# A change to a kernel

A Trainium2 kernel in raw Bass. Each change is traced through the code before it is run; then its result is given, and at the end why.

## The inputs

From the reference program:

~~~python
kernel_name = 'mk_conv_preact_d2_conv_nchw512_6dc32e'
_drawn_inputs = setup_inputs
def setup_inputs(seed: int = 0):
    np.random.seed(seed)
    _w = jnp.asarray
    def _rec_inputs():
        import jax
        import jax.numpy as jnp
        _gk = jax.random.key(seed)
        x = -9.26e-05 + 0.9999 * jax.random.normal(jax.random.fold_in(_gk, 1), (32, 512, 48, 48), jnp.float32)
        return x
    x = _rec_inputs()
    def _L0_conv_setup():
        import jax, jax.numpy as jnp
        import numpy as np
        K = 3
        M = 4
        key = jax.random.key(seed)
        ks = jax.random.split(key, 10)
        N, C, H, W = (32, 512, 48, 48)
        Cm = C // M
        P = 512
        sc = 0.05
        x = jax.random.normal(ks[0], (N, C, H, W), jnp.float32)
        Wc = jax.random.normal(ks[1], (Cm, C), jnp.float32) * sc
        bc = jax.random.normal(ks[2], (Cm,), jnp.float32) * sc
        Wkk = jax.random.normal(ks[3], (K * K,), jnp.float32) * sc
        bkk = jax.random.normal(ks[4], (K * K,), jnp.float32) * sc
        Wck = jax.random.normal(ks[5], (Cm, 2), jnp.float32) * sc
        bck = jax.random.normal(ks[6], (Cm,), jnp.float32) * sc
        b_ad = jax.random.normal(ks[7], (Cm,), jnp.float32) * sc
        Wf = jax.random.normal(ks[8], (P, Cm), jnp.float32) * sc
        bf = jax.random.normal(ks[9], (P,), jnp.float32) * sc
        return {'x': x, 'Wc': Wc, 'bc': bc, 'Wkk': Wkk, 'bkk': bkk, 'Wck': Wck, 'bck': bck, 'b_ad': b_ad, 'Wf': Wf, 'bf': bf}
    _L0_conv_all = _L0_conv_setup()
    _L0_conv_in = {k: v for k, v in _L0_conv_all.items() if k in ('Wc', 'bc', 'Wkk', 'bkk', 'Wck', 'bck', 'b_ad', 'Wf', 'bf', )}
    del _L0_conv_all
    def _L1_conv_setup():
        import jax, jax.numpy as jnp
        import numpy as np
        key = jax.random.key(seed)
        k1, k2 = jax.random.split(key)
        B, Cin, Cout, K, H, W = (32, 16, 16, 3, 256, 256)
        x = jax.random.normal(k1, (1, B * Cin, H, W), dtype=jnp.float32)
        kernels = jax.random.normal(k2, (B * Cout, Cin, K, K), dtype=jnp.float32)
        return {'x': x, 'kernels': kernels, 'batch_size': B}
    _L1_conv_all = _L1_conv_setup()
    _L1_conv_in = {k: v for k, v in _L1_conv_all.items() if k in ('kernels', )}
    del _L1_conv_all
    return {
        "x": x,
        "L0_conv_Wc": _L0_conv_in["Wc"],
        "L0_conv_bc": _L0_conv_in["bc"],
        "L0_conv_Wkk": _L0_conv_in["Wkk"],
        "L0_conv_bkk": _L0_conv_in["bkk"],
        "L0_conv_Wck": _L0_conv_in["Wck"],
        "L0_conv_bck": _L0_conv_in["bck"],
        "L0_conv_b_ad": _L0_conv_in["b_ad"],
        "L0_conv_Wf": _L0_conv_in["Wf"],
        "L0_conv_bf": _L0_conv_in["bf"],
        "L1_conv_kernels": _L1_conv_in["kernels"],
    }
def setup_inputs(seed=0):
    import zlib
    import numpy as np
    out = dict(_drawn_inputs(seed))
    spreads = {}
    factors = {'L0_conv_bc': 8.0,
     'L0_conv_Wkk': 64.0,
     'L0_conv_bkk': 27.782,
     'L0_conv_b_ad': 44.279,
     'L0_conv_bf': 24.515}
    for name, (base, spread) in spreads.items():
        noise = np.random.default_rng([zlib.crc32(name.encode()), seed]).standard_normal(out[name].shape)
        drawn = base * np.exp(spread * noise) if base else spread * noise
        out[name] = jnp.asarray(drawn.astype(out[name].dtype))
    for name, factor in factors.items():
        out[name] = (out[name] * factor).astype(out[name].dtype)
    return out
~~~

## The kernel

This version passes the check below. Parts that the changes do not touch are left out, as marked.

~~~python
from contextlib import ExitStack
import concourse.bass as bass
from concourse import mybir
F32 = mybir.dt.float32
F32R = mybir.dt.float32r
F16 = mybir.dt.float16
ALU = mybir.AluOpType
ACT = mybir.ActivationFunctionType
AX = mybir.AxisListType
P = 128
N, C, H, W = 32, 512, 48, 48
Q = C // P
PX = H * W
CM = 128
TAPS = 9
GC = 16
GQ = P // GC
G = C // GC
OR_ = 6
IR = OR_ + 2
NB = H // OR_
M6 = OR_ * GC
BW = NB * W
ROW = 512
AT = 64
TILES = [(0, 10), (10, 10), (20, 10), (30, 10), (40, 8)]
NT = len(TILES)
MAXW = 480
EPS = 1e-5
XSCALE = 256.0
WSCALE = 8192.0
XS_RING, HL_RING, U_RING = 5, 4, 2
C_BANKS = 3
X_SLOTS = 7
X1_SLOTS = 1
T_SLOTS = 3
T_SLOT = [0, 1, 2, 0]
UNITS = NT * Q
CUNITS = Q * OR_
PAIRS = G // 2
PER_CHUNK = PAIRS // Q
EARLY = {3: (0, 1), 4: (2, 3)}
EARLY_GROUPS = 4
AHEAD = XS_RING
C_AT = {0: 0, 4: 1, 8: 2, 11: 3}
ROOT_FIRST = 6
SCALES_LAST = 14
ROOT_LAST = 29
GATES_EARLY = 3
DYN_EARLY = 4
C_AT_FIRST = {0: 0, 1: 1, 2: 2, 3: 3}
C_AT_LAST = {0: 0, 2: 1, 4: 2, 6: 3}
CELL = 16
BANDS = H // CELL
BAND = CELL * W
HALF = BAND // 2
STATS_IN_B = (1, 2, 3)
STATS_LATE = (0,)
SQUARE_AFTER = {6: 0, 14: 1, 22: 2}
SQUARE_AFTER_LAST = {5: 0, 9: 1, 13: 2, 17: 3}
SUMS_LAST = 7
MEANS_LAST = 8
GROUP_STATS_LAST = 10
SPREAD_LAST = 12
ROOT_AFTER = 23
GATES_AFTER = 27
DYN_HIGH_AFTER = 29
SECOND_ROOT_AT = 0
SPREAD_AFTER = 0
SCALES_BEFORE = 2
MOMENTS_AT = {3: (0, 0), 4: (0, 1)}
MAXIMA_AT = {5: 0}
PREP_MEANS_AT = 6
GROUP_MEAN_AFTER = 7
PREP_VARIANCES_AT = 8
GROUP_VARIANCE_AFTER = 9
PREP_SCALED_AT = 10
KERNEL_INPUTS_AFTER = 11
KERNELS_AFTER = 12
X1_SUMS_AT = 12
X_HIGH_AFTER = {27: (0, 1), 29: (2, 3), 31: (4,)}
DYN_LOW_AT = 13
X_LOW_AT = {13: (0, 1), 14: (2, 3), 15: (4,)}
GATES = 2 * TAPS
def x_slot(c, odd):
    return c if c < 1 else c + 3 * odd
def partition_of(p):
    return GC * {0: 6, 7: 7}.get(p, p - 1)
CONSTS = 10
K_PARTS = 3
T_DMAS = 3
def build(nc, x, wct, bc, kks_in, wrow_in, b_ad, wft, bf, kt, out):
    x_d = x.rearrange("n (q p) h w -> n q p (h w)", q=Q)
    scratch = nc.dram_tensor("x1_rows", (N, Q, OR_, P, ROW), F32, kind="Internal").ap()
# ... lines 95 to 97 left out
    with ExitStack() as ctx:
        def sb(name, shape, dt=F32):
            return ctx.enter_context(nc.sbuf_tensor(name, shape, dt))
        def bank(name):
            return ctx.enter_context(nc.psum_tensor(name, [P, 512], F32))
        def sem(name):
            return ctx.enter_context(nc.semaphore(name))
        big = sb("big", [P, X_SLOTS * PX + T_SLOTS * GQ * BW])
        x1b = sb("x1b", [P, X1_SLOTS, OR_, BW])
# ... lines 107 to 117 left out
        wc = sb("wc", [P, Q, CM])
        wch = sb("wch", [P, Q, CM], F32R)
        wcl = sb("wcl", [P, Q, CM], F32R)
        wfh = sb("wfh", [P, C], F32R)
        wfl = sb("wfl", [P, C], F32R)
        gates = sb("gates", [P, CM])
        wrow = sb("dyn_rows", [P, TAPS * CM])
        ind = sb("ind", [P, GC, GQ])
        ones = sb("ones", [P, P])
        bmat = sb("bmat", [P, CM], F32R)
        onesr = sb("onesr", [P, W], F32R)
        ind8 = sb("ind8", [P, GQ])
        badc = sb("badc", [P, 1])
        bfc = sb("bfc", [P, Q])
        kks = sb("gate_affine", [P, 2])
        eps = sb("eps", [P, 2])
        kout = sb("kout", [P, 4])
        token = sb("token", [P, Q])
        bst = sb("bst", [P, Q, 2 * BANDS, 6])
        mv = sb("mv", [P, Q, 2])
        cent = sb("cent", [P, Q, GATES])
        mx = sb("mx", [P, Q, TAPS])
        negm = sb("negm", [P, Q])
        va = sb("va", [P, 6, Q])
        sums = sb("sums", [P, Q, OR_])
        nmean = sb("nmean", [P, Q])
        cen = sb("cen", [P, Q])
        m2 = sb("m2", [P, Q])
        vb = sb("vb", [P, 5, Q])
        spread = sb("spread", [P, 2, Q, GQ])
        vt = sb("vt", [P, 2, G])
        s_both = sb("s_t", [P, 2, G])
        b_both = sb("b_t", [P, 2, G])
        pac = ctx.enter_context(nc.psum_tensor("pac", [P, C_BANKS, 512], F32))
        pbd = ctx.enter_context(nc.psum_tensor("pbd", [P, 4, 512], F32))
        pb, pd = pbd[:, 0:2, :], pbd[:, 2:4, :]
        ps = bank("ps")
        const_in = sem("const_in")
# ... lines 156 to 170 left out
        bn_done = sem("bn_done")
        max_done = sem("max_done")
        stat_ready = sem("stat_ready")
        cent_done = sem("cent_done")
        gates_relu = sem("gates_relu")
        gates_done = sem("gates_done")
        dyn_mm = sem("dyn_mm")
        dyn_hi = sem("dyn_hi")
        stat_mm = sem("stat_mm")
        stat_mm2 = sem("stat_mm2")
        stat_ready2 = sem("stat_ready2")
        sd_done = sem("sd_done")
        sd2_done = sem("sd2_done")
# ... lines 184 to 211 left out
        def f32(ap):
            return ap.bitcast(F32)
        def dyn_acc(n):
            return pbd[:, 1:4, 0:3 * CM] if is_early(n) else pac[:, :, 0:3 * CM]
        dynh_banks = dynh[:, :, :].rearrange("p (a k) m -> p a (k m)", a=C_BANKS)
        bc_rows = x1b[:, 0, 0, 0:2 * CM].rearrange("p (a m) -> p a m", a=2)
        wf_once = wcs[:, :, :].rearrange("p a b -> p (a b)")
        xb = big[:, 0:X_SLOTS * PX].rearrange("p (s m) -> p s m", m=PX)
        tb = big[:, X_SLOTS * PX:].rearrange("p (a j b w) -> p a j b w", a=T_SLOTS, j=GQ, w=W)
        stage_flat = big[:, X_SLOTS * PX + T_SLOTS * GQ * BW - G * M6 * 3:]
        stage = stage_flat.rearrange("p (g m) -> p g m", m=M6)
        kh_flat = k_h[:, :, :, :].rearrange("p g t m -> p (g t m)")
        kl_flat = k_l[:, :, :, :].rearrange("p g t m -> p (g t m)")
        kt_once = un[:, :, :, :].rearrange("p a b w -> p (a b w)")[:, 0:kt.shape[0] * kt.shape[1] * kt.shape[2] // P]
        kt_flat = kt.rearrange("c g m -> (c g m)").rearrange("(p m) -> p m", p=P)
        def kernel_part(i):
            m = GQ * BW
            b = (2, 0, 1)[i]
            return stage_flat[:, b * m:(b + 1) * m], kh_flat[:, b * m:(b + 1) * m], kl_flat[:, b * m:(b + 1) * m]
        x_flat = big[:, 0:X_SLOTS * PX]
        def is_step(n, k):
            return isinstance(n, int) and n == k
        def is_early(n):
            return is_step(n, 0) or is_step(n, 1)
        def t_slot(n, c):
            if is_step(n, N - 1):
                if c < 2:
                    at = 4 * PX + c * GQ * BW
                    return x_flat[:, at:at + GQ * BW].rearrange("p (j b w) -> p j b w", j=GQ, w=W)
                return tb[:, c - 1, :, :, :]
            return tb[:, T_SLOT[c], :, :, :]
        def s_of(n):
            return s_both[:, 1 if is_step(n, N - 1) else 0, :]
        def b_of(n):
            return b_both[:, 1 if is_step(n, N - 1) else 0, :]
        def x_at(n, c, odd):
            if is_step(n, 1) and c == 0:
                return x1b[:, 0].rearrange("p k m -> p (k m)")
            return xb[:, x_slot(c, odd), :]
        def x1_home(n, c):
            if is_step(n, 0) and c < T_SLOTS:
                return tb[:, c].rearrange("p j b w -> p (j b w)")[:, 0:OR_ * BW].rearrange("p (k m) -> p k m", k=OR_)
            if is_step(n, 0) or is_step(n, 1) and c == 0 or is_step(n, N - 1) and c:
                return xb[:, 0 if is_step(n, 0) else x_slot(c, 0), :].rearrange("p (k m) -> p k m", k=OR_)
            return x1b[:, 0]
        def xs_at(half, i, m):
            lo = i % XS_RING * MAXW
            return xs[:, half, lo:lo + m]
        def y_rows(half, k):
            return xs[:, half, 0:PX].rearrange("p (b k w) -> p k b w", k=OR_, w=W)[:, k]
        def pair_banks(p):
            return pb if p % 2 else pd
        def chunks_of(d, more):
            return C_AT_FIRST if not d else C_AT if more else C_AT_LAST
        def reached(eng, semaphore, value):
            if not isinstance(value, int) or value > 0:
                eng.wait_ge(semaphore, value)
        def images(eng, step):
            step(0, 0, d=False)
            step(1, 1)
            with nc.Fori(2, N - 2, 2, engines=[eng.engine], hint_back_edge=True) as n:
                step(n, 0)
                step(n + 1, 1)
            step(N - 2, 0)
            step(N - 1, 1, more=False)
        block = ctx.enter_context(nc.Block())
        @block.sync
        def _(sp):
            def load_x(n, odd, c):
                if is_step(n, 1):
                    sp.wait_ge(max_done, Q)
                    sp.wait_ge(vec_const, 2)
                if is_step(n, 2) and c == 0:
                    sp.wait_ge(x1_out[0], 2 * 16)
                    sp.wait_ge(sq_done, Q + 1)
                sp.dma_start(x_at(n, c, odd), x_d[n, c]).then_inc(x_in[c], 16)
            def write_x1(n, c):
                dst, made = sc_w[n, c, :, :, AT:AT + BW], n * CUNITS + (c + 1) * OR_
                sp.wait_ge(x1_done, made)
                sp.dma_start(dst, x1_home(n, c)).then_inc(x1_out[c], 16)
            def write_means(n):
                behind, ahead = sc_m[n, 0, :, :, AT + BW:AT + BW + W], sc_m[n, OR_ - 1, :, :, AT - W:AT]
                sp.wait_ge(mrow_done, n + 1)
                sp.dma_start(behind, mrow[:, :, :]).then_inc(behind_out, 16)
                sp.dma_start(ahead, mrow[:, :, :]).then_inc(ahead_out, 16)
# ... lines 297 to 319 left out
            def store(n, c):
                dst, made = out[n, c], n * PAIRS + (c + 1) * PER_CHUNK
                sp.wait_ge(out_done, made)
                sp.dma_start(dst, t_slot(n, c)[0:M6].rearrange("p j b w -> p (j b w)")).then_inc(stored[c], 16)
            def store_pair(n, p):
                at = 2 * p % GQ
                sp.wait_ge(out_done, n * PAIRS + p + 1)
                sp.dma_start(out[n, p // PER_CHUNK, :, at * BW:(at + 2) * BW],
                             t_slot(n, p // PER_CHUNK)[0:M6, at:at + 2].rearrange("p j b w -> p (j b w)")).then_inc(stored[p // PER_CHUNK], 16)
# ... lines 329 to 370 left out
                    load_t(n, 2)
                    store(n - 1, 2)
                    load_t(n, 3)
            for c in range(Q):
                sp.dma_start(xb[:, x_slot(c, 0), :], x_d[0, c]).then_inc(x_in[c], 16)
            sp.wait_ge(vec_const, 1)
            for dst, src in ((wc[:, :, :], wct), (wf_once, wft), (wrow[0:GATES + 1, :], wrow_in), (kks[0:GATES, :], kks_in),
                             (gates[32:33, :], bc.rearrange("(a p) -> a p", a=1)),
                             (badc[:, :], b_ad.rearrange("(p a) -> p a", a=1)), (bfc[:, :], bf),
                             (bc_rows[0:1, 0, :], bc.rearrange("(a p) -> a p", a=1)),
                             (bc_rows[32:33, 0, :], bc.rearrange("(a p) -> a p", a=1)), (kt_once, kt_flat)):
                sp.dma_start(dst, src).then_inc(const_in, 16)
            sp.wait_ge(bands_zero, 1)
            for p in range(IR):
                lo, hi = max(0, p - 2), min(OR_ - 1, p)
                k, at = partition_of(p), 2 - p + lo
                sp.dma_start(stage[k:k + GC, :, lo * GC:(hi + 1) * GC],
                             kt[:, :, at * GC:(at + hi - lo + 1) * GC]).then_inc(kt_in, 16)
            images(sp, step)
            store(N - 2, Q - 1)
# ... lines 391 to 412 left out
            def d_groups(n, groups):
                for g in groups:
                    pool.wait_ge(hl_hi, n * G + g + 1)
                    pool.tensor_tensor(hl[:, g % HL_RING, 1, :, 1:W + 1], un[:, g % U_RING], hl[:, g % HL_RING, 0, :, 1:W + 1],
                                       ALU.subtract).then_inc(hl_lo, 1)
            def step(n, odd, d=True, more=True):
                if d:
                    d_groups(n - 1, range(G))
# ... lines 421 to 423 left out
        def _(act):
            def d_groups(n, groups):
                for g in groups:
                    if g % GQ == 0:
                        act.wait_ge(t_in[g // GQ], (n + 1) * 16 * T_DMAS)
                    if g == 0:
                        act.wait_ge(st_done, n + 1)
                    reached(act, hl_lo, n * G + g - U_RING + 1)
                    act.activation(un[:, g % U_RING], t_slot(n, g // GQ)[:, g % GQ], ACT.Identity,
                                   bias=b_of(n)[:, g:g + 1], scale=s_of(n)[:, g:g + 1]).then_inc(u_done, 1)
                    act.wait_ge(u_done, n * G + g + 1)
                    reached(act, d_mm, n * G + g - HL_RING + 1)
                    act.activation(hl[:, g % HL_RING, 0, :, 1:W + 1], un[:, g % U_RING], ACT.Copy).then_inc(hl_hi, 1)
            def x_high(n, odd, i):
                t, c = divmod(i, Q)
                r0, nr = TILES[t]
                if i == 0:
                    act.wait_ge(negm_done, n + 1)
                    reached(act, c_mm, n * CUNITS)
                if i >= XS_RING:
                    act.wait_ge(a_mm, n * UNITS + i - XS_RING + 1)
                act.activation(xs_at(0, i, nr * W), x_at(n, c, odd)[:, r0 * W:(r0 + nr) * W], ACT.Identity,
                               bias=negm[:, c:c + 1]).then_inc(xs_hi, 1)
            def f_high(n, t):
                r0, nr = TILES[t]
                act.wait_ge(a_mm, n * UNITS + Q * (t + 1))
                act.activation(fh[:, r0 + 1:r0 + 1 + nr, 1:W + 1], pac[:, t % 2, 0:nr * W].rearrange("p (r w) -> p r w", w=W),
                               ACT.Relu).then_inc(f_hi, 1)
            def y_high(n, t):
                nr = TILES[t][1]
                act.wait_ge(b_mm, n * NT + t + 1)
                act.activation(xs_at(0, t, nr * W), pb[:, t % 2, 0:nr * W], ACT.Identity, bias=badc[:, 0:1]).then_inc(y_hi, 1)
            def square(n, c):
                act.wait_ge(x1_done, n * CUNITS + (c + 1) * OR_)
                if c == 0:
                    reached(act, var_done, n)
                act.activation(cen[:, c:c + 1], sums[:, c, 0:1], ACT.Copy, scale=-1.0 / BW).then_inc(cen_done, 1)
                act.wait_ge(cen_done, n * Q + c + 1)
                reached(act, sq_done, n * Q + c)
                act.activation(fl[:, 1:H + 1, 1:W + 1], x1_home(n, c).rearrange("p k (b w) -> p (k b) w", w=W), ACT.Square,
                               bias=cen[:, c:c + 1], accum_out=m2[:, c:c + 1]).then_inc(sq_done, 1)
            def root_first(n):
                act.wait_ge(stat_mm, 3 * n + 2)
                act.activation(va[:, 3, :], ps[:, 8:8 + Q], ACT.Sqrt, bias=eps[:, 0:1]).then_inc(sd_done, 1)
            def root_second(n):
                act.wait_ge(stat_mm2, 2 * n + 2)
                act.activation(vt[:, 0, :], ps[:, 96:96 + G], ACT.Sqrt, bias=eps[:, 1:2],
                               scale=XSCALE ** -2).then_inc(sd2_done, 1)
            def gate_rows(n):
                act.wait_ge(stat_mm, 3 * n + 3)
                act.activation(gates[0:GATES, :], ps[0:GATES, 128:128 + CM], ACT.Relu).then_inc(gates_relu, 1)
                act.wait_ge(gates_relu, n + 1)
                act.activation(gates[0:GATES, :], gates[0:GATES, :], ACT.Identity, bias=kks[0:GATES, 1:2],
                               scale=kks[0:GATES, 0:1]).then_inc(gates_done, 1)
            def dyn_high(n):
                act.wait_ge(dyn_mm, n + 1)
                act.activation(dynh_banks, dyn_acc(n), ACT.Relu).then_inc(dyn_hi, 1)
            def kernels(i):
                if i == 0:
                    act.wait_ge(kt_in, IR * 16)
                    act.wait_ge(vec_const, 3)
                scaled, high, _ = kernel_part(i)
                act.activation(scaled, scaled, ACT.Copy, scale=kout[:, 0:1]).then_inc(k_scaled, 1)
                act.wait_ge(k_scaled, i + 1)
                act.activation(high, scaled, ACT.Copy).then_inc(k_hi, 1)
            def step(n, odd, d=True, more=True):
                for t in range(NT):
# ... lines 491 to 495 left out
                    if is_early(n) and t == GATES_EARLY:
                        act.wait_ge(const_in, CONSTS * 16)
                        gate_rows(n)
                    if is_early(n) and t == DYN_EARLY:
# ... lines 500 to 534 left out
        def _(vec):
            def chain(semaphore, n, per_image):
                count = [0]
                def go(ins):
                    count[0] += 1
                    assert count[0] <= per_image
                    ins.then_inc(semaphore, 1)
                    vec.wait_ge(semaphore, n * per_image + count[0])
                return go
            go_const = chain(dve_const, 0, 5)
            def memsets():
                vec.memset(f32(fh[:, :, :]), 0.0)
                vec.memset(f32(fl[:, :, :]), 0.0)
                vec.memset(hl[:, :, :, :, :], 0.0)
                vec.memset(f32(onesr[:, :]), 1.0)
                vec.memset(ones[:, :], 1.0 / GC)
                vec.memset(gates[:, :], 1.0)
                vec.memset(f32(bmat[:, :]), 0.0)
                vec.memset(eps[:, 0:1], EPS)
                vec.memset(eps[:, 1:2], EPS / XSCALE ** 2).then_inc(vec_const, 1)
            def groups():
                vec.wait_ge(pool_const, 3)
                vec.tensor_reduce(ind8[:, :], ind[:, :, :].rearrange("p c j -> p j c"), AX.X, ALU.add).then_inc(group_const, 1)
                vec.wait_ge(group_const, 1)
                vec.tensor_scalar(ind[:, :, :], ind8[:, :].unsqueeze(1).to_broadcast([P, GC, GQ]), 1.0 / GC, None,
                                  ALU.mult).then_inc(group_const, 1)
            def kernel_maximum():
                vec.wait_ge(const_in, CONSTS * 16)
                vec.tensor_reduce(kout[:, 0:1], kt_once, AX.X, ALU.max, apply_absolute_value=True).then_inc(kmax_part, 1)
            def constants():
                vec.wait_ge(vec_const, 1)
                vec.tensor_copy(bmat[0:1, :], bc_rows[0:1, 0, :])
                vec.tensor_copy(bmat[32:33, :], bc_rows[32:33, 0, :])
                go_const(vec.tensor_copy(wfh[:, :], wf_once))
                vec.tensor_tensor(wfl[:, :], wf_once, f32(wfh[:, :]), ALU.subtract)
                go_const(vec.tensor_tensor(bc_rows[32:33, 1, :], bc_rows[32:33, 0, :], f32(bmat[32:33, :]), ALU.subtract))
                go_const(vec.tensor_copy(bmat[32:33, :], bc_rows[32:33, 1, :]))
                vec.sem_inc(vec_const, 1)
            def kernel_scales():
                vec.wait_ge(kmax_all, 1)
                go_const(vec.tensor_scalar(kout[:, 3:4], kout[:, 1:2], 1e-30, 1.0 / WSCALE, ALU.max, ALU.mult))
                go_const(vec.reciprocal(kout[:, 0:1], kout[:, 3:4]))
                vec.tensor_scalar(kout[:, 2:3], kout[:, 3:4], 1.0 / XSCALE, None, ALU.mult).then_inc(vec_const, 1)
            def inverse_root(out_, sd, half_v, go):
                go(vec.reciprocal(out_, sd))
                go(vec.tensor_tensor(sd, out_, out_, ALU.mult))
                go(vec.tensor_tensor(sd, sd, half_v, ALU.mult))
                return vec.scalar_tensor_tensor(out=out_, in0=sd, scalar=1.5, in1=out_, op0=ALU.add, op1=ALU.mult)
            def moments(n, odd, c, parts=range(2 * BANDS)):
                vec.wait_ge(x_in[c], (n + 1) * 16)
                for i in parts:
                    ins = vec.bn_stats(bst[:, c, i, :], x_at(n, c, odd)[:, i * HALF:(i + 1) * HALF])
                if parts[-1] == 2 * BANDS - 1:
                    ins.then_inc(bn_done, 1)
            def maxima(n, odd, c):
                for band in range(BANDS):
                    src = x_at(n, c, odd)[:, band * BAND:(band + 1) * BAND]
                    ins = vec.tensor_reduce(mx[:, c, 3 * band:3 * band + 3], src.rearrange("p (r l w) -> p l r w", r=CELL, l=3),
                                            AX.XY, ALU.max)
                ins.then_inc(max_done, 1)
            PREP_LINKS = 8
            def prep_means(n):
                vec.wait_ge(bn_done, Q * (n + 1))
                vec.tensor_copy(va[:, 4, 0:1], bst[:, 0, 0, 0:1])
                for c in range(Q):
                    ins = vec.bn_aggr(mv[:, c, :], bst[:, c].rearrange("p t s -> p (t s)"))
                ins.then_inc(stat_ready, 1)
            def prep_variances(n):
                vec.wait_ge(stat_mm, 3 * n + 1)
                vec.tensor_scalar(negm[:, :], ps[:, 0:Q], -1.0, None, ALU.mult).then_inc(negm_done, 1)
                vec.wait_ge(negm_done, n + 1)
                vec.tensor_tensor(va[:, 0, :], mv[:, :, 0], negm[:, :], ALU.add).then_inc(dve_prep, 1)
                vec.wait_ge(dve_prep, PREP_LINKS * n + 1)
                vec.tensor_tensor(va[:, 1, :], va[:, 0, :], va[:, 0, :], ALU.mult).then_inc(dve_prep, 1)
                vec.wait_ge(dve_prep, PREP_LINKS * n + 2)
                vec.tensor_tensor(va[:, 2, :], va[:, 1, :], mv[:, :, 1], ALU.add).then_inc(stat_ready, 1)
            def centred(n):
                vec.wait_ge(max_done, Q * (n + 1))
                vec.tensor_tensor(cent[:, :, 0:TAPS], mx[:, :, :], negm[:, :].unsqueeze(2).to_broadcast([P, Q, TAPS]), ALU.add)
                vec.tensor_copy(cent[:, :, TAPS:GATES], va[:, 0, :].unsqueeze(2).to_broadcast([P, Q, TAPS])).then_inc(cent_done, 1)
            def prep_scaled(n, step):
                if step == 0:
                    at = [2]
                    def go(ins):
                        at[0] += 1
                        ins.then_inc(dve_prep, 1)
                        vec.wait_ge(dve_prep, PREP_LINKS * n + at[0])
                    vec.wait_ge(sd_done, n + 1)
                    go(vec.tensor_scalar(va[:, 4, :], ps[:, 8:8 + Q], EPS, -0.5, ALU.add, ALU.mult))
                    inverse_root(va[:, 5, :], va[:, 3, :], va[:, 4, :], go).then_inc(dve_prep, 1)
                    assert at[0] == 6
                elif step == 1:
                    vec.wait_ge(dve_prep, PREP_LINKS * n + 7)
                    vec.tensor_tensor(wcs[:, :, :], wc[:, :, :], va[:, 5, :].unsqueeze(2).to_broadcast([P, Q, CM]),
                                      ALU.mult).then_inc(stat_ready, 1)
                else:
                    vec.wait_ge(stat_ready, 3 * (n + 1))
                    vec.tensor_copy(wch[:, :, :], wcs[:, :, :]).then_inc(dve_prep, 1)
                    vec.wait_ge(dve_prep, PREP_LINKS * (n + 1))
                    vec.tensor_tensor(wcl[:, :, :], wcs[:, :, :], f32(wch[:, :, :]), ALU.subtract).then_inc(wc_done, 1)
            def dyn_low(n):
                vec.wait_ge(dyn_hi, n + 1)
                vec.scalar_tensor_tensor(out=dynl[:, :, :].rearrange("p (a k) m -> p a (k m)", a=C_BANKS), in0=dyn_acc(n), scalar=0.0, in1=f32(dynh_banks),
                                         op0=ALU.max, op1=ALU.subtract).then_inc(dyn_done, 1)
            STAT_LINKS = 11
            def x1_means(n):
                vec.wait_ge(x1_done, (n + 1) * CUNITS)
                vec.tensor_reduce(vb[:, 0, :], sums[:, :, :], AX.X, ALU.add).then_inc(dve_stat, 1)
                vec.wait_ge(dve_stat, STAT_LINKS * n + 1)
                vec.tensor_scalar(nmean[:, :], vb[:, 0, :], -1.0 / PX, None, ALU.mult).then_inc(nmean_done, 1)
            def x1_group_means(n):
                vec.wait_ge(stat_mm2, 2 * n + 1)
                reached(vec, behind_out, n * 16)
                reached(vec, ahead_out, n * 16)
                vec.tensor_scalar(mrow[:, :, :], ps[:, 32:32 + Q].unsqueeze(2).to_broadcast([P, Q, W]), -1.0, None,
                                  ALU.mult).then_inc(mrow_done, 1)
                vec.tensor_tensor(vb[:, 1, :], ps[:, 32:32 + Q], nmean[:, :], ALU.subtract).then_inc(dve_stat, 1)
                vec.wait_ge(dve_stat, STAT_LINKS * n + 2)
                vec.tensor_tensor(vb[:, 2, :], vb[:, 1, :], vb[:, 1, :], ALU.mult).then_inc(dve_stat, 1)
                vec.wait_ge(cen_done, (n + 1) * Q)
                vec.tensor_tensor(vb[:, 3, :], cen[:, :], nmean[:, :], ALU.subtract).then_inc(dve_stat, 1)
                vec.wait_ge(dve_stat, STAT_LINKS * n + 4)
                vec.tensor_tensor(vb[:, 3, :], vb[:, 3, :], vb[:, 3, :], ALU.mult).then_inc(dve_stat, 1)
                vec.wait_ge(dve_stat, STAT_LINKS * n + 5)
                vec.tensor_tensor(vb[:, 2, :], vb[:, 2, :], vb[:, 3, :], ALU.subtract).then_inc(dve_stat, 1)
            def x1_variances(n):
                vec.wait_ge(sq_done, (n + 1) * Q)
                vec.wait_ge(dve_stat, STAT_LINKS * n + 6)
                vec.scalar_tensor_tensor(out=vb[:, 0, :], in0=m2[:, :], scalar=1.0 / PX, in1=vb[:, 2, :],
                                         op0=ALU.mult, op1=ALU.add).then_inc(var_done, 1)
                vec.wait_ge(var_done, n + 1)
                mask = ind8[:, :].unsqueeze(1).to_broadcast([P, Q, GQ])
                vec.tensor_tensor(spread[:, 0], nmean[:, :].unsqueeze(2).to_broadcast([P, Q, GQ]), mask, ALU.mult)
                vec.tensor_tensor(spread[:, 1], vb[:, 0, :].unsqueeze(2).to_broadcast([P, Q, GQ]), mask,
                                  ALU.mult).then_inc(stat_ready2, 1)
            SCALE_STEPS = 6
# ... lines 671 to 690 left out
            def x_low(n, odd, i):
                t, c = divmod(i, Q)
                r0, nr = TILES[t]
                vec.wait_ge(xs_hi, n * UNITS + i + 1)
                vec.scalar_tensor_tensor(out=xs_at(1, i, nr * W), in0=x_at(n, c, odd)[:, r0 * W:(r0 + nr) * W],
                                         scalar=negm[:, c:c + 1], in1=f32(xs_at(0, i, nr * W)),
                                         op0=ALU.add, op1=ALU.subtract).then_inc(xs_lo, 1)
            def f_low(n, t):
                r0, nr = TILES[t]
                vec.wait_ge(f_hi, n * NT + t + 1)
                if t == 0:
                    reached(vec, sq_done, n * Q)
                vec.scalar_tensor_tensor(out=fl[:, r0 + 1:r0 + 1 + nr, 1:W + 1],
                                         in0=pac[:, t % 2, 0:nr * W].rearrange("p (r w) -> p r w", w=W), scalar=0.0,
                                         in1=f32(fh[:, r0 + 1:r0 + 1 + nr, 1:W + 1]), op0=ALU.max,
                                         op1=ALU.subtract).then_inc(f_lo, 1)
            def y_low(n, t):
                nr = TILES[t][1]
                vec.wait_ge(y_hi, n * NT + t + 1)
                vec.scalar_tensor_tensor(out=xs_at(1, t, nr * W), in0=pb[:, t % 2, 0:nr * W], scalar=badc[:, 0:1],
                                         in1=f32(xs_at(0, t, nr * W)), op0=ALU.add, op1=ALU.subtract).then_inc(y_lo, 1)
            def residual(n, odd, u):
                c, k = divmod(u, OR_)
                if k == 0:
                    if is_step(n, 0):
                        vec.wait_ge(k_lo, K_PARTS)
                    elif c == 0:
                        vec.wait_ge(x1_out[Q - 1], n * 16)
                        vec.wait_ge(sq_done, n * Q)
                        if is_step(n, 1):
                            for before in range(Q - 1):
                                vec.wait_ge(x1_out[before], 16)
                    elif not is_step(n, N - 1):
                        vec.wait_ge(x1_out[c - 1], (n + 1) * 16)
                        vec.wait_ge(sq_done, n * Q + c)
                vec.wait_ge(c_mm, n * CUNITS + u + 1)
                vec.scalar_tensor_tensor(
                    out=x1_home(n, c)[:, k, :].rearrange("p (b w) -> p b w", w=W),
                    in0=pac[:, u % C_BANKS, 0:BW].rearrange("p (b w) -> p b w", w=W), scalar=bfc[:, c:c + 1],
                    in1=x_at(n, c, odd).rearrange("p (b k w) -> p k b w", k=OR_, w=W)[:, k],
                    op0=ALU.add, op1=ALU.add, accum_out=sums[:, c, k:k + 1]).then_inc(x1_done, 1)
            def output(n, p):
                vec.wait_ge(d_mm, n * G + 2 * (p + 1))
                at = 2 * p % GQ
                dst = t_slot(n, p // PER_CHUNK)[0:M6, at:at + 2].rearrange("p j b w -> p j (b w)")
                vec.scalar_tensor_tensor(out=dst, in0=pair_banks(p)[0:M6, :, 0:BW], scalar=kout[0:M6, 2:3], in1=dst,
                                         op0=ALU.mult, op1=ALU.add).then_inc(out_done, 1)
            def step(n, odd, d=True, more=True):
                for t in range(NT):
                    for i in range(t * Q, (t + 1) * Q):
                        if i >= AHEAD:
                            x_low(n, odd, i)
                    if t:
                        f_low(n, t - 1)
                if is_early(n):
                    dyn_low(n)
                f_low(n, NT - 1)
                if is_step(n, 0):
                    kernel_maximum()
# ... lines 750 to 761 left out
                    y_low(n, t)
                if not d:
                    moments(1, 1, 0)
                    maxima(1, 1, 0)
                    prep_means(1)
                for r in range(PAIRS):
                    if d:
                        output(n - 1, r)
                    chunks = chunks_of(d, more)
                    if r in chunks:
                        for u in range(chunks[r] * OR_, (chunks[r] + 1) * OR_):
                            residual(n, odd, u)
                    if not more:
                        if r == SUMS_LAST:
                            x1_means(n)
                        if r == GROUP_STATS_LAST:
                            x1_group_means(n)
                            x1_variances(n)
                        if r == SCALES_LAST:
# ... lines 781 to 795 left out
                    if more:
                        if r == (PREP_SCALED_AT if d else 2):
                            prep_scaled(n + 1, 0)
                            prep_scaled(n + 1, 1)
                        if r == (PREP_SCALED_AT + 1 if d else 2):
                            prep_scaled(n + 1, 2)
                        for i in X_LOW_AT.get(r, ()):
                            x_low(n + 1, 1 - odd, i)
                        if d and r == DYN_LOW_AT:
                            dyn_low(n + 1)
            memsets()
            groups()
            for c in range(Q):
                moments(0, 0, c)
                if c < Q - 1:
                    maxima(0, 0, c)
            prep_means(0)
            prep_variances(0)
            vec.wait_ge(const_in, CONSTS * 16)
            constants()
            for i in range(3):
                prep_scaled(0, i)
            for i in range(AHEAD):
                x_low(0, 0, i)
            maxima(0, 0, Q - 1)
            centred(0)
            images(vec, step)
            for p in range(PAIRS):
                output(N - 1, p)
        @block.tensor
        def _(pe):
            def three(acc, high_w, low_w, high_x, low_x, start, stop):
                pe.matmul(acc, high_w, high_x, start=start, stop=False)
                pe.matmul(acc, high_w, low_x, start=False, stop=False)
                return pe.matmul(acc, low_w, high_x, start=False, stop=stop)
            def a_tile(n, t):
                nr = TILES[t][1]
                if t >= 2:
                    pe.wait_ge(f_lo, n * NT + t - 1)
                acc = pac[:, t % 2, 0:nr * W]
                pe.matmul(acc.rearrange("p (r w) -> p r w", w=W), bmat[:, :], onesr[:, :].unsqueeze(1).to_broadcast([P, nr, W]),
                          start=True, stop=False)
                for c in range(Q):
                    i = t * Q + c
                    pe.wait_ge(xs_lo, n * UNITS + i + 1)
                    three(acc, wch[:, c, :], wcl[:, c, :], xs_at(0, i, nr * W), xs_at(1, i, nr * W),
                          False, c == Q - 1).then_inc(a_mm, 1)
            def b_tile(n, t):
                r0, nr = TILES[t]
                pe.wait_ge(f_lo, n * NT + min(t + 2, NT))
                if t >= 2:
                    pe.wait_ge(y_lo, n * NT + t - 1)
                acc = pb[:, t % 2, 0:nr * W].rearrange("p (r w) -> p r w", w=W)
                for k in (4, 0, 1, 2, 3, 5, 6, 7, 8):
                    dy, dx = divmod(k, 3)
                    lo, hi = max(r0 + dy, 1), min(r0 + dy + nr, H + 1)
                    ins = three(acc[:, lo - r0 - dy:hi - r0 - dy, :], dynh[:, k, :], dynl[:, k, :],
                                fh[:, lo:hi, dx:dx + W], fl[:, lo:hi, dx:dx + W], k == 4, k == TAPS - 1)
                ins.then_inc(b_mm, 1)
            def c_unit(n, u):
                c, k = divmod(u, OR_)
                if u == 0:
                    pe.wait_ge(y_lo, (n + 1) * NT)
                if u >= C_BANKS:
                    pe.wait_ge(x1_done, n * CUNITS + u - C_BANKS + 1)
                three(pac[:, u % C_BANKS, 0:BW].rearrange("p (b w) -> p b w", w=W), wfh[:, c * P:(c + 1) * P], wfl[:, c * P:(c + 1) * P],
                      y_rows(0, k), y_rows(1, k), True, True).then_inc(c_mm, 1)
            def d_pair(n, p):
                reached(pe, out_done, n * PAIRS + p - 1)
                for g in (2 * p, 2 * p + 1):
                    pe.wait_ge(hl_lo, n * G + g + 1)
                    acc = pair_banks(p)[0:M6, g % 2, 0:BW].rearrange("p (b w) -> p b w", w=W)
                    s = g % HL_RING
                    for dx in (1, 0, 2):
                        left, right = max(dx, 1), min(dx + W, W + 1)
                        ins = three(acc[:, :, left - dx:right - dx], k_h[:, g, dx, :], k_l[:, g, dx, :], hl[:, s, 0, :, left:right],
                                    hl[:, s, 1, :, left:right], dx == 1, dx == 2)
                    ins.then_inc(d_mm, 1)
            def group_mean(n):
                pe.wait_ge(stat_ready, 3 * n + 1)
                pe.matmul(ps[:, 0:Q], ind_m, mv[:, :, 0], start=True, stop=True).then_inc(stat_mm, 1)
            def group_variance(n):
                pe.wait_ge(stat_ready, 3 * n + 2)
                pe.matmul(ps[:, 8:8 + Q], ind_m, va[:, 2, :], start=True, stop=True).then_inc(stat_mm, 1)
            def kernel_inputs(n):
                pe.wait_ge(stat_ready, 3 * n + 3)
                pe.wait_ge(cent_done, n + 1)
                acc = ps[0:GATES, 128:128 + CM]
                for c in range(Q):
                    pe.matmul(acc, cent[:, c, :], wcs[:, c, :], start=c == 0, stop=False)
                pe.matmul(acc, f32(onesr[32:33, 0:GATES]), gates[32:33, :], start=False, stop=True).then_inc(stat_mm, 1)
            def dyn_kernels(n):
                pe.wait_ge(gates_done, n + 1)
                for i in range(C_BANKS):
                    ins = pe.matmul(dyn_acc(n)[:, i, :], gates[0:GATES + 1, :], wrow[0:GATES + 1, i * 3 * CM:(i + 1) * 3 * CM],
                                    start=True, stop=True)
                ins.then_inc(dyn_mm, 1)
            def x1_group_means(n):
                pe.wait_ge(nmean_done, n + 1)
                pe.matmul(ps[:, 32:32 + Q], ind_m, nmean[:, :], start=True, stop=True).then_inc(stat_mm2, 1)
            def x1_spread(n):
                pe.wait_ge(stat_ready2, n + 1)
                pe.matmul(ps[:, 64:64 + 2 * G], ones[:, :], spread[:, :, :, :].rearrange("p a q j -> p (a q j)"),
                          start=True, stop=True).then_inc(stat_mm2, 1)
            def step(n, odd, d=True, more=True):
                pe.wait_ge(wc_done, n + 1)
                if not is_early(n):
                    pe.wait_ge(dyn_done, n + 1)
                for t in range(NT):
                    a_tile(n, t)
                    if is_early(n) and t == 1:
                        kernel_inputs(n)
                    if is_early(n) and t == 2:
                        dyn_kernels(n)
                if is_early(n):
                    pe.wait_ge(dyn_done, n + 1)
                if d:
                    reached(pe, out_done, (n - 1) * PAIRS)
                for t in range(NT):
# ... lines 915 to 949 left out
INPUTS = ["x", "wct", "bc", "kks", "wrow", "b_ad", "wft", "bf", "kt"]
def kernel(x, L0_conv_Wc, L0_conv_bc, L0_conv_Wkk, L0_conv_bkk, L0_conv_Wck, L0_conv_bck, L0_conv_b_ad, L0_conv_Wf,
# ... lines 952 to 954 left out
    from concourse.bass_utils import run_bass_kernel_spmd
    kks = np.zeros((GATES, 2), np.float32)
    kks[0:TAPS, 0] = 1.0
    kks[TAPS:, 0] = np.asarray(L0_conv_Wkk)
    kks[TAPS:, 1] = np.asarray(L0_conv_bkk)
    wck = np.asarray(L0_conv_Wck)
    wrow = np.zeros((GATES + 1, TAPS, CM), np.float32)
    for k in range(TAPS):
        wrow[k, k] = wck[:, 1]
        wrow[TAPS + k, k] = wck[:, 0]
    wrow[GATES] = np.asarray(L0_conv_bck)
    laid_out = {
        "x": np.asarray(x).reshape(N, Q, GQ, GC, H, W).transpose(0, 1, 3, 2, 4, 5).reshape(N, C, H, W),
        "wct": np.asarray(L0_conv_Wc).reshape(CM, Q, GQ, GC).transpose(3, 2, 1, 0).reshape(P, Q, CM),
        "bc": np.asarray(L0_conv_bc),
        "kks": kks,
        "wrow": wrow.reshape(GATES + 1, TAPS * CM),
        "b_ad": np.asarray(L0_conv_b_ad),
        "wft": np.asarray(L0_conv_Wf).T.reshape(CM, Q, GQ, GC).transpose(0, 1, 3, 2).reshape(CM, C),
        "bf": np.asarray(L0_conv_bf).reshape(Q, GQ, GC).transpose(2, 1, 0).reshape(P, Q),
        "kt": np.asarray(L1_conv_kernels).reshape(G, GC, GC, 3, 3).transpose(2, 0, 4, 3, 1)[:, :, :, ::-1, :].reshape(GC, G * 3, 3 * GC),
    }
    nc = bacc.Bacc("TRN2", target_bir_lowering=False, num_devices=1, dynamic_dma_scratch_size=1024)
    arrays, aps = {}, {}
    for name in INPUTS:
        a = np.ascontiguousarray(laid_out[name])
        arrays[name] = a
        aps[name] = nc.dram_tensor(name, a.shape, mybir.dt.from_np(a.dtype), kind="ExternalInput").ap()
    out = nc.dram_tensor("out", (N, Q, M6, GQ * BW), F32, kind="ExternalOutput").ap()
# ... lines 984 to 988 left out
~~~

## The check

Each version is built for the chip and then run in the instruction-level simulator with its race detector on. The run must end, and the outputs must be finite and agree with the reference within bounds. A version can fail by a data race, a semaphore race, a deadlock, NaN or inf, wrong values, a read of memory that it has not written, or a refusal by the build. The simulator fills memory that was never written with NaN and refuses most reads of bytes that still belong to an earlier tile.

## Change 1, to the kernel above

~~~diff
--- before.py
+++ after.py
@@ -80,8 +80,10 @@
 X1_SUMS_AT = 12
 X_HIGH_AFTER = {27: (0, 1), 29: (2, 3), 31: (4,)}
 DYN_LOW_AT = 13
+GATE_LOW_AT = 11
 X_LOW_AT = {13: (0, 1), 14: (2, 3), 15: (4,)}
 GATES = 2 * TAPS
+STACK = 2 * 32 + GATES + 1
 def x_slot(c, odd):
     return c if c < 1 else c + 3 * odd
 def partition_of(p):
@@ -121,7 +123,8 @@
         wfh = sb("wfh", [P, C], F32R)
         wfl = sb("wfl", [P, C], F32R)
         gates = sb("gates", [P, CM])
-        wrow = sb("dyn_rows", [P, TAPS * CM])
+        wrow = sb("dyn_rows", [P, TAPS * CM], F32R)
+        gater = sb("gater", [P, CM], F32R)
         ind = sb("ind", [P, GC, GQ])
         ones = sb("ones", [P, P])
         bmat = sb("bmat", [P, CM], F32R)
@@ -137,15 +140,13 @@
         mv = sb("mv", [P, Q, 2])
         cent = sb("cent", [P, Q, GATES])
         mx = sb("mx", [P, Q, TAPS])
-        negm = sb("negm", [P, Q])
         va = sb("va", [P, 6, Q])
         sums = sb("sums", [P, Q, OR_])
-        nmean = sb("nmean", [P, Q])
-        cen = sb("cen", [P, Q])
-        m2 = sb("m2", [P, Q])
+        by_chunk = sb("by_chunk", [P, 4, Q])
+        negm, nmean, cen, m2 = (by_chunk[:, i, :] for i in range(4))
         vb = sb("vb", [P, 5, Q])
-        spread = sb("spread", [P, 2, Q, GQ])
         vt = sb("vt", [P, 2, G])
+        spread = vt[:, :, :].rearrange("p a (q j) -> p a q j", q=Q)
         s_both = sb("s_t", [P, 2, G])
         b_both = sb("b_t", [P, 2, G])
         pac = ctx.enter_context(nc.psum_tensor("pac", [P, C_BANKS, 512], F32))
@@ -174,6 +175,10 @@
         cent_done = sem("cent_done")
         gates_relu = sem("gates_relu")
         gates_done = sem("gates_done")
+        gates_hi = sem("gates_hi")
+        gates_lo = sem("gates_lo")
+        rows_hi = sem("rows_hi")
+        rows_done = sem("rows_done")
         dyn_mm = sem("dyn_mm")
         dyn_hi = sem("dyn_hi")
         stat_mm = sem("stat_mm")
@@ -215,6 +220,7 @@
             return pbd[:, 1:4, 0:3 * CM] if is_early(n) else pac[:, :, 0:3 * CM]
         dynh_banks = dynh[:, :, :].rearrange("p (a k) m -> p a (k m)", a=C_BANKS)
         bc_rows = x1b[:, 0, 0, 0:2 * CM].rearrange("p (a m) -> p a m", a=2)
+        wrow_once = x1b[:, 0].rearrange("p k m -> p (k m)")[:, 2 * CM:(2 + TAPS) * CM]
         wf_once = wcs[:, :, :].rearrange("p a b -> p (a b)")
         xb = big[:, 0:X_SLOTS * PX].rearrange("p (s m) -> p s m", m=PX)
         tb = big[:, X_SLOTS * PX:].rearrange("p (a j b w) -> p a j b w", a=T_SLOTS, j=GQ, w=W)
@@ -281,6 +287,8 @@
                 if is_step(n, 1):
                     sp.wait_ge(max_done, Q)
                     sp.wait_ge(vec_const, 2)
+                    if c == 0:
+                        sp.wait_ge(rows_done, 1)
                 if is_step(n, 2) and c == 0:
                     sp.wait_ge(x1_out[0], 2 * 16)
                     sp.wait_ge(sq_done, Q + 1)
@@ -374,7 +382,7 @@
             for c in range(Q):
                 sp.dma_start(xb[:, x_slot(c, 0), :], x_d[0, c]).then_inc(x_in[c], 16)
             sp.wait_ge(vec_const, 1)
-            for dst, src in ((wc[:, :, :], wct), (wf_once, wft), (wrow[0:GATES + 1, :], wrow_in), (kks[0:GATES, :], kks_in),
+            for dst, src in ((wc[:, :, :], wct), (wf_once, wft), (wrow_once[0:STACK, :], wrow_in), (kks[0:GATES, :], kks_in),
                              (gates[32:33, :], bc.rearrange("(a p) -> a p", a=1)),
                              (badc[:, :], b_ad.rearrange("(p a) -> p a", a=1)), (bfc[:, :], bf),
                              (bc_rows[0:1, 0, :], bc.rearrange("(a p) -> a p", a=1)),
@@ -475,6 +483,9 @@
                 act.wait_ge(gates_relu, n + 1)
                 act.activation(gates[0:GATES, :], gates[0:GATES, :], ACT.Identity, bias=kks[0:GATES, 1:2],
                                scale=kks[0:GATES, 0:1]).then_inc(gates_done, 1)
+                act.wait_ge(gates_done, n + 1)
+                act.activation(gater[0:GATES, :], gates[0:GATES, :], ACT.Copy).then_inc(gates_hi, 1)
+                act.activation(gater[64:64 + GATES, :], gates[0:GATES, :], ACT.Copy).then_inc(gates_hi, 1)
             def dyn_high(n):
                 act.wait_ge(dyn_mm, n + 1)
                 act.activation(dynh_banks, dyn_acc(n), ACT.Relu).then_inc(dyn_hi, 1)
@@ -549,6 +560,7 @@
                 vec.memset(f32(onesr[:, :]), 1.0)
                 vec.memset(ones[:, :], 1.0 / GC)
                 vec.memset(gates[:, :], 1.0)
+                vec.memset(f32(gater[:, :]), 1.0)
                 vec.memset(f32(bmat[:, :]), 0.0)
                 vec.memset(eps[:, 0:1], EPS)
                 vec.memset(eps[:, 1:2], EPS / XSCALE ** 2).then_inc(vec_const, 1)
@@ -575,6 +587,14 @@
                 go_const(vec.tensor_scalar(kout[:, 3:4], kout[:, 1:2], 1e-30, 1.0 / WSCALE, ALU.max, ALU.mult))
                 go_const(vec.reciprocal(kout[:, 0:1], kout[:, 3:4]))
                 vec.tensor_scalar(kout[:, 2:3], kout[:, 3:4], 1.0 / XSCALE, None, ALU.mult).then_inc(vec_const, 1)
+            def dyn_rows():
+                vec.wait_ge(const_in, CONSTS * 16)
+                vec.tensor_copy(wrow[0:STACK, :], wrow_once[0:STACK, :]).then_inc(rows_hi, 1)
+                vec.wait_ge(rows_hi, 1)
+                vec.tensor_tensor(wrow[64:STACK, :], wrow_once[64:STACK, :], f32(wrow[64:STACK, :]), ALU.subtract).then_inc(rows_done, 1)
+            def gate_low(n):
+                vec.wait_ge(gates_hi, 2 * n + 1)
+                vec.tensor_tensor(gater[32:32 + GATES, :], gates[0:GATES, :], f32(gater[0:GATES, :]), ALU.subtract).then_inc(gates_lo, 1)
             def inverse_root(out_, sd, half_v, go):
                 go(vec.reciprocal(out_, sd))
                 go(vec.tensor_tensor(sd, out_, out_, ALU.mult))
@@ -720,7 +740,7 @@
                         if is_step(n, 1):
                             for before in range(Q - 1):
                                 vec.wait_ge(x1_out[before], 16)
-                    elif not is_step(n, N - 1):
+                    elif not is_step(n, N - 1) and not (is_step(n, 1) and c == 1):
                         vec.wait_ge(x1_out[c - 1], (n + 1) * 16)
                         vec.wait_ge(sq_done, n * Q + c)
                 vec.wait_ge(c_mm, n * CUNITS + u + 1)
@@ -740,6 +760,8 @@
                     for i in range(t * Q, (t + 1) * Q):
                         if i >= AHEAD:
                             x_low(n, odd, i)
+                    if is_early(n) and t == NT - 1:
+                        gate_low(n)
                     if t:
                         f_low(n, t - 1)
                 if is_early(n):
@@ -765,12 +787,12 @@
                     maxima(1, 1, 0)
                     prep_means(1)
                 for r in range(PAIRS):
-                    if d:
-                        output(n - 1, r)
                     chunks = chunks_of(d, more)
                     if r in chunks:
                         for u in range(chunks[r] * OR_, (chunks[r] + 1) * OR_):
                             residual(n, odd, u)
+                    if d:
+                        output(n - 1, r)
                     if not more:
                         if r == SUMS_LAST:
                             x1_means(n)
@@ -801,6 +823,8 @@
                             prep_scaled(n + 1, 2)
                         for i in X_LOW_AT.get(r, ()):
                             x_low(n + 1, 1 - odd, i)
+                        if d and r == GATE_LOW_AT:
+                            gate_low(n + 1)
                         if d and r == DYN_LOW_AT:
                             dyn_low(n + 1)
             memsets()
@@ -817,6 +841,7 @@
                 prep_scaled(0, i)
             for i in range(AHEAD):
                 x_low(0, 0, i)
+            dyn_rows()
             maxima(0, 0, Q - 1)
             centred(0)
             images(vec, step)
@@ -885,9 +910,12 @@
                     pe.matmul(acc, cent[:, c, :], wcs[:, c, :], start=c == 0, stop=False)
                 pe.matmul(acc, f32(onesr[32:33, 0:GATES]), gates[32:33, :], start=False, stop=True).then_inc(stat_mm, 1)
             def dyn_kernels(n):
-                pe.wait_ge(gates_done, n + 1)
+                pe.wait_ge(gates_hi, 2 * n + 2)
+                pe.wait_ge(gates_lo, n + 1)
+                if isinstance(n, int) and n == 0:
+                    pe.wait_ge(rows_done, 1)
                 for i in range(C_BANKS):
-                    ins = pe.matmul(dyn_acc(n)[:, i, :], gates[0:GATES + 1, :], wrow[0:GATES + 1, i * 3 * CM:(i + 1) * 3 * CM],
+                    ins = pe.matmul(dyn_acc(n)[:, i, :], gater[0:STACK, :], wrow[0:STACK, i * 3 * CM:(i + 1) * 3 * CM],
                                     start=True, stop=True)
                 ins.then_inc(dyn_mm, 1)
             def x1_group_means(n):
@@ -958,17 +986,19 @@
     kks[TAPS:, 0] = np.asarray(L0_conv_Wkk)
     kks[TAPS:, 1] = np.asarray(L0_conv_bkk)
     wck = np.asarray(L0_conv_Wck)
-    wrow = np.zeros((GATES + 1, TAPS, CM), np.float32)
-    for k in range(TAPS):
-        wrow[k, k] = wck[:, 1]
-        wrow[TAPS + k, k] = wck[:, 0]
-    wrow[GATES] = np.asarray(L0_conv_bck)
+    wrow = np.zeros((STACK, TAPS, CM), np.float32)
+    for at in (0, 32, 64):
+        for k in range(TAPS):
+            wrow[at + k, k] = wck[:, 1]
+            wrow[at + TAPS + k, k] = wck[:, 0]
+        if at != 32:
+            wrow[at + GATES] = np.asarray(L0_conv_bck)
     laid_out = {
         "x": np.asarray(x).reshape(N, Q, GQ, GC, H, W).transpose(0, 1, 3, 2, 4, 5).reshape(N, C, H, W),
         "wct": np.asarray(L0_conv_Wc).reshape(CM, Q, GQ, GC).transpose(3, 2, 1, 0).reshape(P, Q, CM),
         "bc": np.asarray(L0_conv_bc),
         "kks": kks,
-        "wrow": wrow.reshape(GATES + 1, TAPS * CM),
+        "wrow": wrow.reshape(STACK, TAPS * CM),
         "b_ad": np.asarray(L0_conv_b_ad),
         "wft": np.asarray(L0_conv_Wf).T.reshape(CM, Q, GQ, GC).transpose(0, 1, 3, 2).reshape(CM, C),
         "bf": np.asarray(L0_conv_bf).reshape(Q, GQ, GC).transpose(2, 1, 0).reshape(P, Q),
~~~

### Trace

1. Hunks in order.
   - Constants: `GATE_LOW_AT = 11` and `STACK = 2 * 32 + GATES + 1` = 64 + 18 + 1 = 83.
   - Buffers: `wrow` becomes F32R and `gater` [128, 128] F32R is new. `negm, nmean, cen, m2` become slices of `by_chunk`, and `spread` becomes a view of `vt`.
   - Semaphores: `gates_hi`, `gates_lo`, `rows_hi`, `rows_done`.
   - `wrow_once`: x1b columns 256 to 1407. `load_x(1, ., 0)` waits on `rows_done`. The constant DMA now targets `wrow_once[0:83]`.
   - ACT `gate_rows`: two copies into `gater` at partitions 0 and 64, each raising `gates_hi`.
   - Vector: memset of `gater`, new `dyn_rows`, new `gate_low`.
   - `residual`: skips two waits for n = 1, c = 1.
   - Vector `step`: `gate_low(n)` at t == 4 for early images, `output` moved after `residual`, `gate_low(n + 1)` at r == 11.
   - PE `dyn_kernels`: waits on `gates_hi`, `gates_lo`, `rows_done`, then one K = 83 F32R matmul per bank.
   - Host: `wrow` stacked three times, with the bias rows at 18 and 82.

2. Does the stacked product give the old sum? `gater` holds the high part at 0..17, the low part at 32..49 and the high part again at 64..81. The memset leaves 1 in every other row. `wrow` holds high weights at 0..18 and 32..49 and residuals at 64..82. Rows 19..31, 50..63 are zero. The sum is gh·wh + gl·wh + gh·wl + bh + bl. Rows 50 and 51..63 meet ones times zero. The arithmetic is sound.

3. Are the new operands legal? `gate_low` reads `gates[0:18]` and `gater[0:18]`, both starting in quadrant 0, and writes at 32. `dyn_rows` subtracts two inputs that both start at 64. The Trainium skill's VectorE page warns only about two SBUF inputs in different quadrants, and none differ here. The matmul output is 384 fp32 columns, within one bank.

4. Who writes `wrow_once` before it is read, and who overwrites it? `dyn_rows` waits for `const_in` at 160, and the list still has ten DMAs. Columns 256..1407 lie beside `bc_rows` (0..255) and inside the 2304 of `x1b[:, 0]`. The next writer is the load of image 1 chunk 0, which now waits `sp.wait_ge(rows_done, 1)`. Closed.

5. Does `spread` on `vt` collide? The vector engine writes it and raises `stat_ready2`. PE reads it and raises `stat_mm2`. ACT writes `vt[:, 0, :]` only after `act.wait_ge(stat_mm2, 2 * n + 2)`, so the read is over. `x1_scales` is left out, so its use of `vt[:, 1]` is not traced.

6. Is `gater` safely reused between images? ACT rewrites it after `stat_mm` 3n+3, which comes from `kernel_inputs(n)`, later on PE than `dyn_kernels(n - 1)`. The Trainium skill's TensorE page says matmuls complete in program order, so the old read is done.

7. Can the moved `output` stall the steady state? At r = 11 `residual` for chunk 3 needs `sq_done` from square 2, which follows group 22. Group 22 needs `d_mm` 19, from pair 9, which needs eight outputs. Eleven are done. The sync engine's order is left out, so its part stays open.

8. Can `gate_low(n + 1)` at r = 11 be met? It needs `gate_rows` after group 27. Group 27 needs `d_mm` 24, so pair 11, so ten outputs. `kernel_inputs` after pair 11 needs `stat_ready`, given at r = 10. Nothing printed demands an output after r = 11 there.

9. Now the early images, n = 0. PE runs `a_tile` 0 and 1, `kernel_inputs(0)`, `a_tile` 2, and then, at `if is_early(n) and t == 2:`, `dyn_kernels(0)`. That call now begins with `pe.wait_ge(gates_hi, 2 * n + 2)` and `pe.wait_ge(gates_lo, n + 1)`. At this point units 0..11 have run, so `a_mm` is 12. `a_tile` 3 cannot be issued until `gates_lo` reaches 1.

10. Who raises `gates_lo` to 1? Only `gate_low(0)`, on the vector engine, under `if is_early(n) and t == NT - 1:`. NT is 5, so this is t = 4. It stands after that trip's loop `for i in range(t * Q, (t + 1) * Q)`, which issues `x_low` for i = 16, 17, 18, 19.

11. Can those four finish with `a_mm` at 12?
   - `x_low(0, 0, 16)` waits for `xs_hi` 17. `x_high(16)` waits for `a_mm` at 16 - 5 + 1 = 12, which is met.
   - `x_low(0, 0, 17)` waits for `xs_hi` 18. `x_high(17)` waits for `a_mm` at 17 - 5 + 1 = 13. Count 13 is unit 12, the first unit of tile 3, which PE issues only after `dyn_kernels(0)`.

12. Does anything else break the ring? `xs_hi` comes only from `x_high`, and `a_mm` only from `a_tile`. ACT's exact interleaving of `x_high` with `gate_rows` is partly left out. Wherever ACT stands, `x_high(17)` carries its own printed wait for 13. The `AHEAD` loop covers only i = 0..4. The call at r = 11 has `if d`, and serves images 2 and later. So the cycle is: PE waits for `gates_lo`, the vector engine for `xs_hi` 18, ACT for `a_mm` 13, and `a_mm` 13 for PE.

13. Was the old order free of it? `dyn_kernels` waited only for `gates_done`, which ACT gives at `t == GATES_EARLY` = 3 with no vector step behind tile 3. The new vector link placed at t = 4 is what ties the knot. At t = 3 the last `x_low` would be i = 15, needing `a_mm` 11; t = 4 goes past 12.

14. Remaining places. In `residual` the skipped waits for n = 1, c = 1 guard `x1b[:, 0]`. Image 1 chunk 0 lives in xb slot 0, so `x1_out[0]` is not what guards that write. The chunk-0 pass reads `x1b` as its input before the chunk-1 write, with the `d_mm` waits of four outputs between them, and `square(1, 0)` reads slot 0. The other readers of x1b are ACT's x_high and the vector engine's moments, both earlier. Space: `gater` adds 512 bytes a partition and `spread` gives back 256. The total cannot be formed from the printed buffers.

15. Weighing: the cycle in steps 9 to 12 occurs in image 0, on every schedule, before any output is produced. The open points (the sync order, the space total) are possible only, and no race or wrong value was found ahead of it. The forecast is a deadlock, met in the first image as PE waits for `gates_lo` after tile 2.

Verdict before the run: it deadlocks (chance of passing: 3 in 100).

### Result

The version deadlocked.

~~~text
DeadlockException: Deadlock detected!
simulate(): machine quiescent with 36 timeline(s) still parked — deadlock:
  core 0 I-1212: parked on SemWait { wait: SyncWait { sync_type: semaphore, id: 141, ant_name: Some("a_mm"), wait_mode: sem_ge_imm, wait_value: Some(13), wait_reg: None }, receive_overhead_ns: 8 }
  core 0 I-3177: parked on SemWait { wait: SyncWait { sync_type: semaphore, id: 139, ant_name: Some("xs_hi"), wait_mode: sem_ge_imm, wait_value: Some(18), wait_reg: None }, receive_overhead_ns: 7 }
[cut]
~~~

## Trying a fix

Steps 9 to 12 found this: `a_mm` 13 is the wait of `x_high(0, 0, 17)`, and `xs_hi` 18 that of `x_low(0, 0, 17)`. The printed part is cut before any `gates_lo` wait. `gate_low(0)` must precede every tile-4 `x_low`.

~~~diff
--- before.py
+++ after.py
@@ -761,5 +761,5 @@
                         if i >= AHEAD:
                             x_low(n, odd, i)
-                    if is_early(n) and t == NT - 1:
+                    if is_early(n) and t == GATES_EARLY:
                         gate_low(n)
                     if t:
~~~

At t = 3 the last `x_low` before `gate_low` is unit 15, which needs `a_mm` 11; tile 2 gives 12 before `dyn_kernels`. ACT already reached `gate_rows` there in the passing kernel. Images 0 and 1 both gain. No count or buffer changes. The main risk is hidden behind this fault: at r = 11 `residual` now runs with eleven outputs done, and the left-out sync order could want twelve for `store(n - 1, 2)`. The space total is likely fine, since the run began. Chance of passing: 85 in 100.

The patched version passed the check.

The run confirms that `gate_low` at `t == GATES_EARLY` cures the deadlock in the simulator; the patched version was not run on a chip. All of the change stays, but in images 0 and 1 vector now waits for the gates before `f_low(n, 2)` and units 16 to 19. "must precede every tile-4 `x_low`" is too strong: unit 16 needs only `a_mm` 12. Calling `dyn_kernels` after tile 3 would also give `a_mm` 16, enough for units 16 to 19, but it depends on where ACT's left-out lines put `dyn_high`. "ACT already reached `gate_rows` there" rests on left-out lines.

## Why change 1 failed

The rule is from the code: an in-order queue must not wait on an increment that lies behind work which needs what that queue has still to issue. Before the change `dyn_kernels` waited only for `gates_done`, an ACT increment that needs no `x_low` beyond tile 2. These are real semaphore waits, so a chip would hang too.

The trace in hindsight. Step 11 decided it, with steps 9 and 10, and all three hold.

One step is false in detail. Step 14 says "The other readers of x1b are ACT's x_high and the vector engine's moments"; for image 1 chunk 0, `maxima` and `x_low` read it through `x_at` as well. Both are earlier on the vector queue, and `residual`'s wait for `c_mm` covers them, since `c_unit` first waits for `y_lo`, so the finding stands.

Steps 5, 7 and 12 touched left-out lines (`x1_scales`, the sync order, ACT's interleaving) and said so. The patched version keeps the `vt` view, the skipped `residual` waits and the moved `output`, and passes, which settles them for the simulator only.

To carry over. When an instruction in the middle of a ring-fed loop gains a wait on another engine, count the ring's semaphore at that point and compare it with what that engine must finish before its increment; here 12 stood against 13.
